# A change to a kernel

A Trainium2 kernel in raw Bass. Each change is traced through the code before it is run; then its result is given, and at the end why.

## The inputs

From the reference program:

~~~python
kernel_name = 'mk_adaln_ffn_d1_seqx_r4_50c2d7'
_drawn_inputs = setup_inputs
def setup_inputs(seed: int=0):
    np.random.seed(seed)
    _w = jnp.asarray
    def _rec_inputs():
        import jax
        import jax.numpy as jnp
        _rk = jax.random.key(seed)
        x = -1.394e-06 + 0.9999 * jax.random.normal(jax.random.fold_in(_rk, 1), (16, 256, 512), jnp.float32)
        _lenS = 256 - jax.random.randint(jax.random.fold_in(_rk, 7), (16,), 0, max(1, 256 // 4) + 1, jnp.int32)
        _lenS2 = 256 - jax.random.randint(jax.random.fold_in(_rk, 8), (16,), 0, max(1, 256 // 4) + 1, jnp.int32)
        cond_2048 = -0.00499425 + 1.0058 * jax.random.normal(jax.random.fold_in(_rk, 11), (16, 512), jnp.float32)
        return (x, cond_2048)
    x, cond_2048 = _rec_inputs()
    def _L0_cond_setup():
        import jax, jax.numpy as jnp
        import numpy as np
        B, T, D = (16, 128, 512)
        key = jax.random.key(seed)
        k0, k1, k2, k3 = jax.random.split(key, 4)
        scale = 1.0 / np.sqrt(D)
        return {'initial_state': jax.random.normal(k0, (B, D), jnp.float32), 'inputs': jax.random.normal(k1, (B, T, D), jnp.float32), 'W_ih': jax.random.normal(k2, (D, 3 * D), jnp.float32) * scale, 'W_hh': jax.random.normal(k3, (D, 3 * D), jnp.float32) * scale, 'b_ih': jnp.zeros((3 * D,), jnp.float32), 'b_hh': jnp.zeros((3 * D,), jnp.float32)}
    _L0_cond_all = _L0_cond_setup()
    _L0_cond_in = {k: v for k, v in _L0_cond_all.items() if k in ('W_ih', 'W_hh', 'b_ih', 'b_hh')}
    del _L0_cond_all
    def _L0_ffn_setup():
        import jax, jax.numpy as jnp
        import numpy as np
        NUM_EXPERTS = 16
        C = 1.0
        key = jax.random.key(seed)
        k1, k2, k3 = jax.random.split(key, 3)
        b, s, h = (4, 512, 512)
        return {'x': jax.random.normal(k1, (b, s, h), dtype=jnp.float32), 'router_w': jax.random.normal(k2, (h, NUM_EXPERTS), dtype=jnp.float32) * 0.02, 'router_b': jnp.zeros((NUM_EXPERTS,), dtype=jnp.float32), 'expert_w': jax.random.normal(k3, (h, h), dtype=jnp.float32) * 0.02, 'expert_b': jnp.zeros((h,), dtype=jnp.float32)}
    _L0_ffn_all = _L0_ffn_setup()
    _L0_ffn_in = {k: v for k, v in _L0_ffn_all.items() if k in ('router_w', 'router_b', 'expert_w', 'expert_b')}
    del _L0_ffn_all
    return {'x': x, 'cond_2048': cond_2048, 'L0_cond_W_ih': _L0_cond_in['W_ih'], 'L0_cond_W_hh': _L0_cond_in['W_hh'], 'L0_cond_b_ih': _L0_cond_in['b_ih'], 'L0_cond_b_hh': _L0_cond_in['b_hh'], 'L0_ffn_router_w': _L0_ffn_in['router_w'], 'L0_ffn_router_b': _L0_ffn_in['router_b'], 'L0_ffn_expert_w': _L0_ffn_in['expert_w'], 'L0_ffn_expert_b': _L0_ffn_in['expert_b']}
def setup_inputs(seed=0):
    import zlib
    import numpy as np
    out = dict(_drawn_inputs(seed))
    spreads = {'L0_cond_b_ih': (0.0, 0.8),
     'L0_cond_b_hh': (0.0, 0.8),
     'L0_ffn_router_b': (0.0, 0.8),
     'L0_ffn_expert_b': (0.0, 0.718)}
    factors = {'cond_2048': 8.0, 'L0_cond_W_hh': 4.561, 'L0_ffn_router_w': 3.627}
    for name, (base, spread) in spreads.items():
        noise = np.random.default_rng([zlib.crc32(name.encode()), seed]).standard_normal(out[name].shape)
        drawn = base * np.exp(spread * noise) if base else spread * noise
        out[name] = jnp.asarray(drawn.astype(out[name].dtype))
    for name, factor in factors.items():
        out[name] = (out[name] * factor).astype(out[name].dtype)
    return out
~~~

## The kernel

This version passes the check below. Parts that the changes do not touch are left out, as marked.

~~~python
import concourse.bass as bass
from concourse import mybir
from contextlib import ExitStack
def gru_expert_choice_kernel(nc, x, cond, w_ih, w_hh, b_ih, b_hh, router_w, router_b, expert_w, expert_b, out):
    F32, F16, BF16, U16 = mybir.dt.float32, mybir.dt.float16, mybir.dt.bfloat16, mybir.dt.uint16
    ALU = mybir.AluOpType
    ACT = mybir.ActivationFunctionType
    AX = mybir.AxisListType
    B, T, D = x.shape
    NE = router_w.shape[1]
    P = 128
    Q = 32
    J = P // Q
    K = D // P
    KH = K // 2
    G = 3
    S = Q // B
    TT = P // B
    NT = T // TT
    NB = T // S
    CAP = (B * T) // NE
    NG = 4
    NI = P // NE
    QUAD = 4
    SEG = B * NG
    HC = KH * Q
    IN, R_, Z_, HN = 0, HC, 2 * HC, 3 * HC
    GC = 4 * HC
    PAIRS = 3
    GROUP = 2 * S
    GROUPS = T // GROUP
    UPPER_ROUNDS, LOWER_ROUNDS = 14 // 2, 16 // 2
    XS = 16
    SOFT_AT, EXP_AT = [4, 5, 6, 12, 13, 14, 15], 7
    PAD = P
    IN_LOOP = 12
    UNITS = K * 4
    FIRST = 18
    PORTIONS = [4, 3, 3, 3, 3]
    TURN = GROUP * len(PORTIONS)
    BANKS = 6
    LAST_UNITS, SOFTMAX_UNITS, ROUND_UNITS, SHORT_UNITS = [3, 6, 6, 6], 20, 10, 4
    EVACUATED = 9
    IN_PSUM = IN_LOOP + EVACUATED
    PSUM_PLACES = [0, 1, 2, 3, 4, 9, 14, 18, 22, 27, 31]
    stored_tiles, psum_tiles = iter(range(IN_PSUM)), iter(range(IN_PSUM, NT))
    OUT_ORDER = [next(psum_tiles if i in PSUM_PLACES else stored_tiles) for i in range(NT)]
    FFN_LOADS = (3 + NI + K) * 16
    X_DMAS = J * S * 16
    x_blocks = x.rearrange("b (n r j) (k i c) -> n i r b (j k) c", j=J, r=S, k=K, i=J)
    x_rows = x.rearrange("b (n t) d -> n b t d", t=TT)
    out_rows = out.rearrange("b (n t) d -> n b t d", t=TT)
    ctx = ExitStack()
    with ctx:
        def sb(name, shape, dt=F32):
            return ctx.enter_context(nc.sbuf_tensor(name, shape, dt))
        def pb(name, shape):
            return ctx.enter_context(nc.psum_tensor(name, shape, F32))
        def sem(name):
            return ctx.enter_context(nc.semaphore(name))
        whh = sb("whh", [P, K, G, D])
        wih = sb("wih", [P, K, 1 + G, D])
        we = sb("we", [P, K, D])
        wr = sb("wr", [P, 2, K, Q])
        be = sb("be", [P, D])
        br = sb("br", [P, 1])
        bias = sb("bias", [P, 2, GC])
        zeros = sb("zeros", [P, SEG])
        zeros16 = sb("zeros16", [P, D], BF16)
# ... lines 70 to 76 left out
        tok = sb("tok", [P, PAD + NT * D])
# ... lines 78 to 85 left out
        new_n = [sb(f"new_n{a}", [P, KH, B]) for a in range(2)]
        def tile(n):
            return tok[:, PAD + n * D:PAD + (n + 1) * D]
        x_first = tile(NT - 2)
# ... lines 90 to 94 left out
        xs = sb("xs", [P, XS, D])
        def xs_tile(n):
            late = n - XS
            if late < 0:
                return xs[:, n, :]
            if late < K * G:
                return whh[:, late // G, late % G, :]
            return w_sums[:, :, :, :, :].rearrange("p s k g c -> p (s k g c)")[:, (late - K * G) * D:(late - K * G + 1) * D]
# ... lines 103 to 113 left out
        before = sb("before", [P, P], F16)
# ... lines 115 to 129 left out
        R = sb("R", [P, SEG], F16)
# ... lines 131 to 134 left out
        weight = sb("weight", [P, NG, NI])
# ... lines 136 to 142 left out
        weight_ps = gates[1][1][:, 2 * SEG:2 * SEG + NG * NI]
        def bank(n):
            return ffn_ps if n < IN_LOOP else ffn_ring[(n - IN_LOOP) % BANKS]
        wih_loaded = [sem(f"wih_loaded{kc}") for kc in range(K)]
# ... lines 147 to 176 left out
        p1_copied = sem("p1_copied")
        p6_done = sem("p6_done")
        p6_copied = sem("p6_copied")
        p5_done = sem("p5_done")
        p5_taken = sem("p5_taken")
        p5_added = sem("p5_added")
        p7_done = sem("p7_done")
        p7_taken = sem("p7_taken")
        p7_added = sem("p7_added")
        gh_done = [sem(f"gh_done{a}") for a in range(2)]
        th_ready = [sem(f"th_ready{a}") for a in range(2)]
        u_ready = [sem(f"u_ready{a}") for a in range(2)]
        v_ready = [sem(f"v_ready{a}") for a in range(2)]
        n_ready = [sem(f"n_ready{a}") for a in range(2)]
        zT_ready = [sem(f"zT_ready{a}") for a in range(2)]
        nT_ready = [sem(f"nT_ready{a}") for a in range(2)]
        new_n_ready = [sem(f"new_n_ready{a}") for a in range(2)]
        h_ready = [sem(f"h_ready{a}") for a in range(2)]
        half_h_ready = sem("half_h_ready")
        ffn_preset = sem("ffn_preset")
        ffn_done = sem("ffn_done")
        ffn_stored = sem("ffn_stored")
        log_done = sem("log_done")
        soft = sem("soft")
        log_taken = sem("log_taken")
        soft_exp = sem("soft_exp")
        shifted = sem("shifted")
        cand_ready = sem("cand_ready")
        cnt_own = sem("cnt_own")
        cnt_all = sem("cnt_all")
        thr_moved = sem("thr_moved")
        thr_turned = sem("thr_turned")
        key_ready = sem("key_ready")
        cnt_act = sem("cnt_act")
        reached_ready = sem("reached_ready")
        R_ready = sem("R_ready")
        R_summed = sem("R_summed")
        chosen_ready = sem("chosen_ready")
        weight_done = sem("weight_done")
        xs_loaded = [sem(f"xs_loaded{p}") for p in range(4)]
        out_ready = sem("out_ready")
        stored = sem("stored")
        ctx.enter_context(nc.allow_low_precision(reason="whole numbers of at most D, exact in float16"))
        block = ctx.enter_context(nc.Block())
        @block.sync
        def _(sp):
            def load_x(n):
                for i in range(J):
                    for r in range(S):
                        rows = slice(Q * i + B * r, Q * i + B * (r + 1))
                        sp.dma_start(x_in[rows, n % 2, :].rearrange("p (jk c) -> p jk c", c=Q),
                                     x_blocks[n, i, r]).then_inc(x_loaded[n % 2], 16)
            sp.dma_start(x_first, x_rows[0]).then_inc(first_loaded, 16)
            for kc in range(K):
                sp.dma_start(wih[:, kc, 1:, :].rearrange("p g d -> p (g d)"),
                             w_ih[kc * P:(kc + 1) * P, :]).then_inc(wih_loaded[kc], 16)
            for kc in range(K):
                sp.dma_start(whh[:, kc, :, :].rearrange("p g d -> p (g d)"),
                             w_hh[kc * P:(kc + 1) * P, :]).then_inc(whh_loaded[kc], 16)
            sp.wait_ge(whh_loaded[K - 1], 16)
            load_x(1)
            sp.wait_ge(start_zeroed, 2)
            for hi in range(2):
                sp.dma_start(wr[:, hi, :, hi * NE:(hi + 1) * NE],
                             router_w.rearrange("(k p) e -> p k e", p=P)).then_inc(ffn_w_loaded, 16)
            for i in range(NI):
                sp.dma_start(br[i * NE:(i + 1) * NE, :],
                             router_b.rearrange("(e o) -> e o", o=1)).then_inc(ffn_w_loaded, 16)
            sp.dma_start(be[:, :], expert_b.partition_broadcast(P)).then_inc(ffn_w_loaded, 16)
            def load_xs(n):
                sp.dma_start(xs_tile(n), x_rows[n]).then_inc(xs_loaded[n // 8], 16)
            for n in range(2, NT):
                if n >= 3:
                    sp.wait_ge(xT_ready, (n - 1) * K)
                load_x(n)
                if n == 2:
                    for k in range(K):
                        sp.wait_ge(h_ready[1], 4 + k)
                        sp.dma_start(we[:, k, :], expert_w[k * P:(k + 1) * P, :]).then_inc(ffn_w_loaded, 16)
                if n - 2 < XS:
                    load_xs(n - 2)
            sp.wait_ge(gh_done[1], T)
            for n in range(XS, NT):
                if n > XS:
                    sp.wait_ge(cnt_all, n - XS)
                load_xs(n)
            for i in range(0, NT, 2):
                sp.wait_ge(out_ready, i + 1)
                sp.dma_start(out_rows[OUT_ORDER[i]], tile(OUT_ORDER[i])).then_inc(stored, 16)
            sp.wait_ge(stored, NT * 16)
        @block.gpsimd
        def _(pool):
            step = 0
            def then_step(ins):
                nonlocal step
                step += 1
                ins.then_inc(masks_step, 1)
                pool.wait_ge(masks_step, step)
            def fill(out_, columns, p):
                return nc.gpsimd.affine_select(out=out_, in_=out_, pattern=[*[[0, c] for c in columns], [-1, NE]],
                                               compare_op=ALU.not_equal, fill=1.0, base=-p, channel_multiplier=1)
            nc.gpsimd.memset(ones, 1.0).then_inc(ones_ready, 1)
            then_step(nc.gpsimd.memset(ident, 0.0))
            nc.gpsimd.affine_select(out=ident, in_=ident, pattern=[[-1, P]], compare_op=ALU.not_equal, fill=1.0, base=0,
                                    channel_multiplier=1).then_inc(ident_ready, 1)
            nc.gpsimd.memset(tok[:, 0:PAD], 0.0).then_inc(pad_cleared, 1)
            then_step(nc.gpsimd.memset(same_expert[:, :], 0.0))
            then_step(nc.gpsimd.memset(before[:, :], 0.0))
            then_step(nc.gpsimd.memset(group_of[:, :], 1.0))
            for i in range(NI):
                then_step(fill(same_expert[:, :], [NI], NE * i))
            by_group = before[:, :].rearrange("p (j h e) -> p j h e", j=J, h=2)
            for j in range(J):
                for hi in range(2):
                    p = Q * j + NE * hi
                    if j + 1 < J:
                        then_step(fill(by_group[:, j + 1:, hi, :], [J - 1 - j], p))
                    if hi == 0:
                        then_step(fill(by_group[:, :, 1, :], [J], p))
            then_step(nc.gpsimd.affine_select(out=group_of[:, :], in_=group_of[:, :], pattern=[[-NE, NI]],
                                              compare_op=ALU.is_ge, fill=0.0, base=0, channel_multiplier=1))
            nc.gpsimd.affine_select(out=group_of[:, :], in_=group_of[:, :], pattern=[[NE, NI]], compare_op=ALU.is_ge,
                                    fill=0.0, base=NE - 1, channel_multiplier=-1).then_inc(masks_ready, 1)
        @block.scalar
        def _(act):
            act.dma_start(bih[:, 0, :], b_ih.rearrange("(o g c) -> o g c", o=1, g=G)[:, 2]).then_inc(b_loaded, 16)
            act.dma_start(bih[:, 1:, :], b_ih.rearrange("(o g c) -> o g c", o=1, g=G)[:, 0:2]).then_inc(b_loaded, 16)
            act.dma_start(bhh, b_hh.rearrange("(o g c) -> o g c", o=1, g=G)).then_inc(b_loaded, 16)
            act.dma_start(h0, cond).then_inc(h0_loaded, 16)
            act.wait_ge(start_zeroed, 1)
            nc.scalar.activation(warm[:, 1:2], warm[:, 0:1], ACT.Tanh)
            def preset_bank(ps, a):
                return nc.scalar.activation(ps[:, 0:GC], bias[:, a, :], ACT.Copy)
            def preset_hn(ps, a):
                return nc.scalar.activation(ps[:, HN:GC], bias[:, a, HN:GC], ACT.Copy)
            def begin_group(g):
                preset_hn(gates[2 * g % PAIRS][1], 1)
                preset_bank(gates[2 * g % PAIRS][0], 0).then_inc(first_preset, 1)
            def copy_p1(g):
                act.wait_ge(p1_done, g)
                first, second = gates[2 * g % PAIRS]
                nc.scalar.activation(second[:, IN:HN], first[:, IN:HN], ACT.Copy).then_inc(p1_copied, 1)
            def copy_p6(g):
                third, fourth = gates[(2 * g + 1) % PAIRS]
                if g == 1:
                    act.wait_ge(bias_turned, 1)
                preset_bank(fourth, 1).then_inc(fourth_preset, 1)
                preset_hn(third, 0)
                act.wait_ge(p6_done, g)
                nc.scalar.activation(third[:, IN:HN], gates[2 * g % PAIRS][1][:, IN:HN], ACT.Copy).then_inc(p6_copied, 1)
            def take_p5(g):
                act.wait_ge(p5_done, g)
                nc.scalar.activation(p5[:, :], gates[(2 * g + 1) % PAIRS][1][:, IN:HN], ACT.Copy).then_inc(p5_taken, 1)
            def take_p7(g):
                act.wait_ge(p7_done, g)
                nc.scalar.activation(p7[:, :], gates[(2 * g + 1) % PAIRS][0][:, IN:HN], ACT.Copy).then_inc(p7_taken, 1)
            def tanh_rz(t, a):
                act.wait_ge(gh_done[a], t + 1)
                nc.scalar.activation(th[a][:, :, :].rearrange("p g c -> p (g c)"), gates[t // S % PAIRS][a][:, R_:HN], ACT.Tanh,
                                     scale=0.5).then_inc(th_ready[a], 1)
            def tanh_n(t, a):
                act.wait_ge(v_ready[a], t + 1)
                nc.scalar.activation(n_t[a][:, :], v[a][:, :], ACT.Tanh).then_inc(n_ready[a], 1)
            def preset_ffn(n):
                earlier = [m for m in range(min(n, IN_PSUM)) if bank(m) is bank(n)]
                if earlier:
                    act.wait_ge(ffn_stored, earlier[-1] + 1)
                nc.scalar.activation(bank(n)[:, :], be[:, :], ACT.Copy).then_inc(ffn_preset, 1)
            def store_ffn(n):
                act.wait_ge(ffn_done, n + 1)
                act.wait_ge(log_done, n // QUAD + 1)
                nc.scalar.activation(tile(n), bank(n)[:, :], ACT.Copy).then_inc(ffn_stored, 1)
            def exp_scores(g):
                act.wait_ge(shifted, g + 1)
                nc.scalar.activation(scores, scores, ACT.Exp).then_inc(soft_exp, 1)
            act.wait_ge(bias_summed, 1)
            for a in range(2):
                nc.scalar.activation(bias[:, a, :], gates[0][a][:, 0:GC], ACT.Copy).then_inc(bias_ready, 1)
            act.wait_ge(bias_ready, 2)
            for a in range(2):
                preset_bank(gates[1][a], a).then_inc(preset[a], 1)
            act.wait_ge(h0_ready, 1)
            begin_group(1)
            for t in range(T):
# ... lines 361 to 377 left out
                if t == FIRST - GROUP:
                    act.wait_ge(ffn_w_loaded, FFN_LOADS)
                    preset_ffn(0)
                n, portion = divmod(t - FIRST + GROUP, TURN)
# ... lines 382 to 389 left out
                    preset_ffn(IN_LOOP + 3)
                    store_ffn(IN_LOOP - 1)
                    preset_ffn(IN_LOOP + 4)
            preset_ffn(IN_LOOP + 5)
            exp_scores(NG - 1)
            def count_third(r, key):
                act.wait_ge(cand_ready, r)
                nc.scalar.activation(junk[2], key, ACT.Sign, bias=cand[:, 2:3],
                                     accum_out=cnt[:, 2:3]).then_inc(cnt_act, 1)
            for r in range(1, UPPER_ROUNDS + LOWER_ROUNDS + 1):
                if r == 1 or r == UPPER_ROUNDS + 1:
                    act.wait_ge(key_ready, NG if r == 1 else NG + 1)
                count_third(r, upper if r <= UPPER_ROUNDS else lower)
                if r % 2:
                    store_ffn(IN_LOOP + r // 2)
                else:
                    preset_ffn(IN_LOOP + BANKS + r // 2 - 1)
            preset_ffn(IN_LOOP + EVACUATED + BANKS - 2)
            store_ffn(IN_PSUM - 1)
            preset_ffn(IN_PSUM + BANKS - 1)
            for i in range(NT):
                if OUT_ORDER[i] >= IN_PSUM and OUT_ORDER[i] + BANKS < NT:
                    act.wait_ge(out_ready, i + 1)
                    preset_ffn(OUT_ORDER[i] + BANKS)
                if i % 2:
                    act.wait_ge(out_ready, i + 1)
                    act.dma_start(out_rows[OUT_ORDER[i]], tile(OUT_ORDER[i])).then_inc(stored, 16)
        @block.tensor
        def _(pe):
            def by_tile(w, kc, a):
                return w[:, kc, 0:G, a * HC * J:(a + 1) * HC * J].rearrange("p g (k j c) -> p j g k c", j=J, c=Q)
            def project(q, a, kc):
                for j in range(J):
                    mm = nc.tensor.matmul(gates[q][a][Q * j:Q * (j + 1), IN:HN].rearrange("b (g k c) -> b g k c", g=G, k=KH),
                                          xT[:, 0, kc, Q * q:Q * (q + 1)], by_tile(wih, kc, a)[:, j],
                                          start=False, stop=(kc == K - 1), skip_group_check=True)
                return mm
            def product(ps, rows, columns):
                for k in range(KH):
                    for j in range(J):
                        mm = nc.tensor.matmul(ps[Q * j:Q * (j + 1), IN:HN].rearrange("b (g k c) -> b g k c", g=G, k=KH),
                                              rows(k), columns(k, j), start=False, stop=(k == KH - 1), skip_group_check=True)
                return mm
            def part(half, a):
                return lambda k, j: by_tile(wih, half * KH + k, a)[:, j]
            def t3(k, j):
                return wih[:, 0:G, G, k * HC * J:(k + 1) * HC * J].rearrange("p g (k j c) -> p j g k c", j=J, c=Q)[:, j]
            def w_sum(i):
                return lambda k, j: w_sums[:, i, k, :, :].rearrange("p g (k j c) -> p j g k c", j=J, c=Q)[:, j]
            def x_part(g, block, half):
                n, first = g // 2, (g % 2 * 2 + block) * Q
                return lambda k: xT[:, n % 2, half * KH + k, first:first + Q]
            def x_sum(g, i):
                return lambda k: xS[:, g // 2 % 2, i - 1, k, g % 2, :]
# ... lines 444 to 472 left out
            def recurrent(t, a, kc):
# ... lines 474 to 480 left out
                for j in range(J):
                    mm = nc.tensor.matmul(gates[t // S % PAIRS][a][Q * j:Q * j + rows, R_:GC].rearrange("b (g k c) -> b g k c", g=G, k=KH),
                                          columns, by_tile(whh, kc, a)[:, j],
                                          start=False, stop=(kc == K - 1), skip_group_check=True)
                if kc == K - 1:
                    mm.then_inc(gh_done[a], 1)
            def step(t):
                if t:
                    pe.wait_ge(h_ready[0], t)
                else:
                    pe.wait_ge(h0_ready, 1)
                if t == 0:
                    for kc in range(K):
                        pe.wait_ge(whh_loaded[kc], 16)
                        for a in range(2):
                            recurrent(t, a, kc)
                    return
                for kc in range(KH):
                    recurrent(t, 0, kc)
                if t % S == 1:
                    pe.wait_ge(v_ready[1], t)
                recurrent(t, 1, 0)
                pe.wait_ge(h_ready[1], t)
                for kc in range(KH, K):
                    recurrent(t, 0, kc)
                for kc in range(1, K):
                    recurrent(t, 1, kc)
            unit = 0
            def expert(units, widest=1):
                nonlocal unit
                last = min(unit + units, NT * UNITS)
                while unit < last:
                    n, kc, quarter = unit // UNITS, unit % UNITS // 4, unit % 4
                    width = widest if quarter == 0 and unit + widest <= last else 1
                    unit += width
                    cols = slice(quarter * P, (quarter + width) * P)
                    if kc == 0 and quarter == 0:
                        pe.wait_ge(ffn_preset, n + 1)
                    for j in range(J):
                        mm = nc.tensor.matmul(bank(n)[Q * j:Q * (j + 1), cols], tile(n)[:, kc * P + Q * j:kc * P + Q * (j + 1)],
                                              we[:, kc, cols], start=False, stop=(kc == K - 1), skip_group_check=True)
                    if kc == K - 1 and quarter + width == 4:
                        mm.then_inc(ffn_done, 1)
            def router(quad):
                g, hi = quad // 2, quad % 2
                if hi == 0 and g:
                    pe.wait_ge(log_taken, g)
                for kc in range(K):
                    if quad == NT // QUAD - 1 and kc % KH == 0:
                        pe.wait_ge(h_ready[kc // KH], T)
                    for j in range(J):
                        mm = nc.tensor.matmul(log_ps[Q * j:Q * (j + 1), g, :], wr[:, hi, kc, :],
                                              tile(quad * QUAD + j)[:, kc * P:(kc + 1) * P],
                                              start=False, stop=(kc == K - 1), skip_group_check=True)
                mm.then_inc(log_done, 1)
            def set_bits(ps):
                for j in range(J):
                    mm = nc.tensor.matmul(ps[Q * j:Q * (j + 1), :], zeros16[:, 0:Q], zeros16[:, :], start=True, stop=True,
                                          skip_group_check=True)
                return mm
            pe.wait_ge(zeros16_ready, 1)
            for ps in (ffn_ps, gates[2][0], gates[0][0], gates[0][1], gates[1][0], gates[1][1], gates[2][1],
                       log_ps[:, :, :].rearrange("p g c -> p (g c)")):
                set_bits(ps)
            pe.wait_ge(ident_ready, 1)
            pe.wait_ge(first_loaded, 16)
            for k in range(K):
                mm = nc.tensor.matmul(ffn_ps[:, k * P:(k + 1) * P], x_first[:, k * P:(k + 1) * P], ident,
                                      start=False, stop=True, skip_group_check=True)
            mm.then_inc(x_first_turned, 1)
            pe.wait_ge(h0_loaded, 16)
            for k in range(K):
                mm = nc.tensor.matmul(gates[2][0][:, k * B:(k + 1) * B], h0[:, k * P:(k + 1) * P], ident[0:B, 0:B],
                                      start=False, stop=True, skip_group_check=True)
            mm.then_inc(h0_turned, 1)
            pe.wait_ge(ones_ready, 1)
            pe.wait_ge(b_loaded, 3 * 16)
            for a in range(2):
                for b, first in ((bih, IN), (bhh, R_)):
                    for j in range(J):
                        mm = nc.tensor.matmul(gates[0][a][Q * j:Q * (j + 1), first:first + G * HC]
                                              .rearrange("b (g k c) -> b g k c", g=G, k=KH), ones,
                                              b[:, :, a * HC * J:(a + 1) * HC * J].rearrange("p g (k j c) -> p j g k c", j=J, c=Q)[:, j],
                                              start=False, stop=(b is bhh), skip_group_check=True)
            mm.then_inc(bias_summed, 1)
            pe.wait_ge(xT_ready, K)
            for q in range(2):
                for a in range(2):
                    pe.wait_ge(bias_ready if q == 0 else preset[a], a + 1 if q == 0 else 1)
                for kc in range(K):
                    pe.wait_ge(wih_turned, kc + 1)
                    for a in range(2):
                        mm = project(q, a, kc)
                    if q == 1 and kc == KH - 1:
                        mm.then_inc(plain_used, 1)
            pe.wait_ge(pad_cleared, 1)
            for t in range(T):
# ... lines 578 to 592 left out
            def sum_counts(own, third=None):
                if third is not None:
                    pe.wait_ge(cnt_act, third)
                pe.wait_ge(cnt_own, own)
                c = 1 if third is None else 3
                nc.tensor.matmul(cnt_ps[:, 0:c], same_expert[:, :], cnt[:, 0:c],
                                 start=True, stop=True).then_inc(cnt_all, 1)
            pe.wait_ge(masks_ready, 1)
            for r in range(1, UPPER_ROUNDS + 1):
                sum_counts(r, r)
                expert(ROUND_UNITS if r < UPPER_ROUNDS else SHORT_UNITS)
            sum_counts(UPPER_ROUNDS + 1)
            expert(ROUND_UNITS)
            for r in range(UPPER_ROUNDS + 2, UPPER_ROUNDS + LOWER_ROUNDS + 2):
                sum_counts(r, r - 1)
                expert(ROUND_UNITS if r < UPPER_ROUNDS + LOWER_ROUNDS + 1 else SHORT_UNITS)
            sum_counts(UPPER_ROUNDS + LOWER_ROUNDS + 2)
            expert(SHORT_UNITS)
            pe.wait_ge(R_ready, 1)
            nc.tensor.matmul(R_total_ps, same_expert[:, :], R[:, :], start=True, stop=True)
            nc.tensor.matmul(R_before_ps, before[:, :], R[:, :], start=True, stop=True).then_inc(R_summed, 1)
            expert(ROUND_UNITS + SHORT_UNITS)
            for g in range(NG):
                pe.wait_ge(chosen_ready, g + 1)
                mm = nc.tensor.matmul(weight_ps[:, g * NI:(g + 1) * NI], chosen[:, g * P:(g + 1) * P],
                                      group_of[:, :], start=True, stop=True, skip_group_check=True)
            mm.then_inc(weight_done, 1)
            expert(NT * UNITS, widest=4)
        @block.vector
        def _(dve):
            V = nc.vector
            V.memset(zeros16[:, :], 0.0).then_inc(zeros16_ready, 1)
            V.memset(warm[:, :], 0.0).then_inc(start_zeroed, 1)
            V.memset(wr[:, :, :, :], 0.0).then_inc(start_zeroed, 1)
            V.memset(zeros[:, :], 0.0)
            def turn_x(n, k):
                if k == 0:
                    dve.wait_ge(x_loaded[n % 2], (n + 1) // 2 * X_DMAS)
                V.transpose(xT[:, n % 2, k, :].rearrange("p (r j b) -> p j r b", r=S, j=J),
                            x_in[:, n % 2, :].rearrange("p (j k c) -> p k j c", j=J, k=K)[:, k]).then_inc(xT_ready, 1)
            def sum_x(n, i):
                by_part = xT[:, n % 2, :, :].rearrange("p (half k) (g block q) -> p half block k g q", half=2, g=2, block=2)
                a11, a21, a12, a22 = (by_part[:, half, block] for half in range(2) for block in range(2))
                s1, s2 = (xS[:, n % 2, c] for c in range(2))
                in0, in1, op = {1: (a21, a22, ALU.add), 2: (s1, a11, ALU.subtract), 3: (a11, a21, ALU.subtract),
                                4: (a12, s2, ALU.subtract)}[i]
                if i == 1:
                    dve.wait_ge(xT_ready, (n + 1) * K)
                if i == 2 or i == 4:
                    dve.wait_ge(xS_ready, n * 4 + i // 2)
                V.tensor_tensor(xS[:, n % 2, i - 1], in0, in1, op).then_inc(xS_ready, 1)
            def add_p5(g):
                dve.wait_ge(p5_taken, g)
                second = gates[2 * g % PAIRS][1]
                V.tensor_tensor(second[:, IN:HN], second[:, IN:HN], p5[:, :], ALU.add).then_inc(p5_added, 1)
            def add_p7(g):
                dve.wait_ge(p7_taken, g)
                fourth = gates[(2 * g + 1) % PAIRS][1]
                V.tensor_tensor(fourth[:, IN:HN], fourth[:, IN:HN], p7[:, :], ALU.add).then_inc(p7_added, 1)
            dve.wait_ge(x_first_turned, 1)
            for k in range(K):
# ... lines 654 to 657 left out
            dve.wait_ge(h0_ready, 1)
            V.tensor_scalar(half_h[:, :, :], h0_t.rearrange("p (k b) -> p k b", k=K), 0.5, None, ALU.mult).then_inc(half_h_ready, 1)
            for kc in range(K):
                dve.wait_ge(wih_loaded[kc], 16)
# ... lines 662 to 669 left out
            dve.wait_ge(w_summed, 1)
            V.tensor_tensor(w_sums[:, 0], T3, b11, ALU.add).then_inc(w_summed, 1)
            dve.wait_ge(w_summed, 2)
            V.tensor_tensor(w_sums[:, 1], b21, w_sums[:, 0], ALU.subtract).then_inc(w_summed, 1)
# ... lines 674 to 679 left out
            def step(t):
# ... lines 681 to 685 left out
                def take_r(a):
                    dve.wait_ge(th_ready[a], t + 1)
                    V.scalar_tensor_tensor(u[a][:, :], th[a][:, 0, :], 1.0, ps[a][:, HN:GC], ALU.add, ALU.mult).then_inc(u_ready[a], 1)
                def add_in(a):
                    dve.wait_ge(u_ready[a], t + 1)
                    V.scalar_tensor_tensor(v[a][:, :], u[a][:, :], 0.5, ps[a][:, IN:R_], ALU.mult, ALU.add).then_inc(v_ready[a], 1)
                def turn_z(a):
                    V.transpose(zT[a][:, :, :].rearrange("p k q -> p (k q)"), th[a][:, 1, :]).then_inc(zT_ready[a], 1)
                def take_z(a):
                    dve.wait_ge(zT_ready[a], t + 1)
                    dve.wait_ge(half_h_ready, t + 1)
                    V.scalar_tensor_tensor(z_h[a][:, :, :], zT[a][:, :, rows], 1.0, half_h[:, chunks[a], :], ALU.add, ALU.mult)
                def turn_n(a):
                    dve.wait_ge(n_ready[a], t + 1)
                    V.transpose(nT[a][:, :, :].rearrange("p k q -> p (k q)"), n_t[a][:, :]).then_inc(nT_ready[a], 1)
                def take_n(a):
                    dve.wait_ge(nT_ready[a], t + 1)
                    V.scalar_tensor_tensor(new_n[a][:, :, :], zT[a][:, :, rows], 1.0, nT[a][:, :, rows],
                                           ALU.subtract, ALU.mult).then_inc(new_n_ready[a], 1)
                def new_state(a):
                    dve.wait_ge(new_n_ready[a], t + 1)
                    V.scalar_tensor_tensor(by_chunk[:, chunks[a]], new_n[a][:, :, :], -0.5, z_h[a][:, :, :],
                                           ALU.mult, ALU.add).then_inc(h_ready[a], 1)
                take_r(0)
                add_in(0)
# ... lines 711 to 723 left out
                if t + 1 < T:
                    V.tensor_scalar(half_h[:, :, :], by_chunk, 0.5, None, ALU.mult).then_inc(half_h_ready, 1)
            chain = 0
            def mark(ins):
                nonlocal chain
                chain += 1
                ins.then_inc(soft, 1)
                return chain
            def link(ins):
                mark(ins)
                dve.wait_ge(soft, chain)
            def soften(g, i):
                cols = slice(g * P, (g + 1) * P)
                def by_row(of):
                    return of[:, :].unsqueeze(2).broadcast_to([P, P // NE, NE])
# ... lines 739 to 755 left out
                if i == 6:
                    link(V.transpose(Sc[:, cols], by_token_scores[:, :]))
                    V.tensor_copy(upper[:, cols], S_halves[:, cols, 1]).then_inc(key_ready, 1)
            S_halves = Sc.bitcast(U16).rearrange("p (n two) -> p n two", two=2)
            def start_search(thr_part, rounds):
                V.memset(thr_part[:, :], 0.0)
                for c in range(3):
                    unit = float(1 << 2 * rounds - 2)
                    V.memset(steps[:, 0, c:c + 1], (unit, 2 * unit, -3 * unit)[c])
                    V.memset(steps[:, 0, 3 + c:4 + c], (unit, unit, -unit)[c])
                    last = V.memset(cand[:, c:c + 1], (unit, 2 * unit, 0.5 - 3 * unit)[c])
                last.then_inc(cand_ready, 1)
            V.memset(target[:, 0:2], float(CAP))
            V.memset(target[:, 2:3], float(2 * CAP - B * T))
            start_search(thr_upper, UPPER_ROUNDS)
            for t in range(T):
                n, tt = t // TT, t % TT
                step(t)
                if t == 2 * TT:
                    dve.wait_ge(ffn_w_loaded, FFN_LOADS)
                    V.tensor_scalar(log_ps[:, :, :], log_ps[:, :, :], br[:, 0:1], None, ALU.add).then_inc(log_biased, 1)
                at = tt - 2 if n == 0 else tt
                if n + 1 < NT and 0 <= at < 2:
# ... lines 779 to 793 left out
            for i in range(len(SOFT_AT)):
                soften(NG - 1, i)
            dve.wait_ge(key_ready, NG)
            def count(key):
                for c in range(2):
                    last = V.tensor_scalar(junk[c], key, cand[:, c:c + 1], None, ALU.is_ge, ALU.add,
                                           accum_out=cnt[:, c:c + 1])
                last.then_inc(cnt_own, 1)
            def prepare(thr_part, new, moved):
                V.tensor_scalar(thr_away[:, :], thr_part[:, :], -1.0, 0.5, ALU.mult, ALU.add).then_inc(thr_turned, 1)
                V.tensor_scalar(steps[:, 1 - new, :], steps[:, new, :], 0.25, None, ALU.mult)
                V.scalar_tensor_tensor(base[:, 0:2], steps[:, new, 0:2], 0.25, thr_part[:, :].broadcast_to([P, 2]),
                                       ALU.mult, ALU.add)
                dve.wait_ge(thr_turned, moved + 1)
                V.scalar_tensor_tensor(base[:, 2:3], steps[:, new, 2:3], 0.25, thr_away[:, :], ALU.mult, ALU.add)
            def reach(r, moved):
                dve.wait_ge(cnt_all, r)
                V.scalar_tensor_tensor(reached[:, :], cnt_ps[:, 0:3], 1.0, target[:, :], ALU.mult, ALU.is_ge,
                                       accum_out=n_reached[:, :]).then_inc(reached_ready, 1)
                dve.wait_ge(reached_ready, moved + 1)
            def move(out_, thr_part, last_steps):
                V.scalar_tensor_tensor(out_, steps[:, last_steps, 3:4], n_reached[:, :], thr_part[:, :],
                                       ALU.mult, ALU.add).then_inc(thr_moved, 1)
            def refine(r, moved, thr_part, key, new, turned):
                reach(r, moved)
                V.scalar_tensor_tensor(cand[:, :], steps[:, 1 - new, 3:6], n_reached[:, :],
                                       base[:, :], ALU.mult, ALU.add).then_inc(cand_ready, 1)
                move(thr_part[:, :], thr_part, 1 - new)
                dve.wait_ge(cand_ready, moved + 2)
                count(key)
                dve.wait_ge(thr_moved, moved + 1)
                prepare(thr_part, new, turned)
# ... lines 826 to 841 left out
            V.tensor_scalar(target[:, 2:3], cnt_ps[:, 0:1], -2.0, float(2 * CAP - B * T), ALU.mult, ALU.add)
            dve.wait_ge(key_ready, NG + 1)
            count(lower)
            prepare(thr_lower, 0, UPPER_ROUNDS)
            LOW = UPPER_ROUNDS + 2
# ... lines 847 to 849 left out
            ALL_ROUNDS = UPPER_ROUNDS + LOWER_ROUNDS
# ... lines 851 to 855 left out
            S_by_token = Sc.rearrange("p (g b t) -> p b g t", g=NG, b=B)
            V.tensor_scalar(above, Sc, thr[:, :], None, ALU.is_gt, ALU.add, accum_out=cnt[:, 0:1]).then_inc(cnt_own, 1)
            link(V.tensor_scalar(tie.rearrange(by_token, b=B, g=NG), S_by_token, thr[:, :], None, ALU.is_equal))
            V.tensor_reduce(R[:, :], tie.rearrange("p (s t) -> p s t", s=SEG), AX.X, ALU.add).then_inc(R_ready, 1)
            prefix_set = mark(V.tensor_tensor_scan(prefix, tie, zeros16[:, :], 0.0, ALU.add, ALU.add))
            dve.wait_ge(cnt_all, ALL_ROUNDS + 2)
            V.tensor_scalar(need[:, :], cnt_ps[:, 0:1], -1.0, float(CAP), ALU.mult, ALU.add)
            dve.wait_ge(R_ready, 1)
            dve.wait_ge(R_summed, 1)
            others_set = mark(V.tensor_tensor(others[:, :], R_total_ps, R[:, :], ALU.subtract))
            dve.wait_ge(soft, prefix_set)
            mark(V.tensor_tensor(rank, prefix, tie, ALU.mult))
            dve.wait_ge(soft, others_set)
            scan_set = mark(V.tensor_tensor_scan(scan_b[:, :], others[:, :], zeros[:, :], 0.0, ALU.add, ALU.add))
            mark(V.scalar_tensor_tensor(above, Sc, thr[:, :], Sc, ALU.is_ge, ALU.mult))
            dve.wait_ge(soft, scan_set)
            link(V.tensor_tensor(offset[:, :], scan_b[:, :], others[:, :], ALU.subtract))
            link(V.scalar_tensor_tensor(offset[:, :], offset[:, :], need[:, :], R_before_ps,
                                        ALU.subtract, ALU.add))
            link(V.tensor_scalar(fit[:, :], offset[:, :], -1.0, 0.0, ALU.mult, ALU.max))
            link(V.tensor_tensor(prefix.rearrange("p (s t) -> p s t", s=SEG), rank.rearrange("p (s t) -> p s t", s=SEG),
                                 fit[:, :].unsqueeze(2).broadcast_to([P, SEG, TT]), ALU.is_le))
            fits = prefix.rearrange("p (b g t) -> p g b t", b=B, g=NG)
            for g in range(NG):
                cols = slice(g * P, (g + 1) * P)
                V.tensor_tensor(chosen[:, cols].rearrange("p (b t) -> p b t", b=B),
                                above[:, cols].rearrange("p (b t) -> p b t", b=B), fits[:, g],
                                ALU.mult).then_inc(chosen_ready, 1)
            dve.wait_ge(weight_done, 1)
            link(V.tensor_copy(weight[:, :, :], weight_ps.rearrange("p (g i) -> p g i", g=NG)))
            for p in range(4):
                dve.wait_ge(xs_loaded[p], 8 * 16)
            for n in OUT_ORDER:
                if n < IN_PSUM:
                    dve.wait_ge(ffn_stored, n + 1)
                else:
                    dve.wait_ge(ffn_done, n + 1)
                g, i = n // 8, 2 * (n % QUAD) + n // QUAD % 2
                V.scalar_tensor_tensor(tile(n), tile(n) if n < IN_PSUM else bank(n)[:, :], weight[:, g, i:i + 1],
                                       xs_tile(n),
                                       ALU.mult, ALU.add).then_inc(out_ready, 1)
_INS = ["x", "cond_2048", "L0_cond_W_ih", "L0_cond_W_hh", "L0_cond_b_ih", "L0_cond_b_hh", "L0_ffn_router_w",
        "L0_ffn_router_b", "L0_ffn_expert_w", "L0_ffn_expert_b"]
def kernel(**inputs):
    import numpy as _np
    import concourse.bacc as _bacc
    from concourse import mybir as _mybir
    from concourse.bass_utils import run_bass_kernel_spmd as _run
    nc = _bacc.Bacc("TRN2", target_bir_lowering=False, num_devices=1)
    arrays, args = {}, []
    for name in _INS:
        a = _np.ascontiguousarray(inputs[name])
        arrays[f"in_{name}"] = a
        args.append(nc.dram_tensor(f"in_{name}", a.shape, _mybir.dt.from_np(a.dtype), kind="ExternalInput").ap())
    shape = inputs["x"].shape
    args.append(nc.dram_tensor("out", shape, _mybir.dt.from_np(_np.dtype("float32")), kind="ExternalOutput").ap())
    gru_expert_choice_kernel(nc, *args)
    r = _run(nc, [arrays], core_ids=[0])
    return r.results[0]["out"]
~~~

## The check

Each version is built for the chip and then run in the instruction-level simulator with its race detector on. The run must end, and the outputs must be finite and agree with the reference within bounds. A version can fail by a data race, a semaphore race, a deadlock, NaN or inf, wrong values, a read of memory that it has not written, or a refusal by the build. The simulator fills memory that was never written with NaN and refuses most reads of bytes that still belong to an earlier tile.

## Change 1, to the kernel above

~~~diff
--- before.py
+++ after.py
@@ -45,6 +45,7 @@
     PSUM_PLACES = [0, 1, 2, 3, 4, 9, 14, 18, 22, 27, 31]
     stored_tiles, psum_tiles = iter(range(IN_PSUM)), iter(range(IN_PSUM, NT))
     OUT_ORDER = [next(psum_tiles if i in PSUM_PLACES else stored_tiles) for i in range(NT)]
+    HALVES = [slice(0, D // 2), slice(D // 2, D)]
     FFN_LOADS = (3 + NI + K) * 16
     X_DMAS = J * S * 16
     x_blocks = x.rearrange("b (n r j) (k i c) -> n i r b (j k) c", j=J, r=S, k=K, i=J)
@@ -195,6 +196,7 @@
         half_h_ready = sem("half_h_ready")
         ffn_preset = sem("ffn_preset")
         ffn_done = sem("ffn_done")
+        last_done = sem("last_done")
         ffn_stored = sem("ffn_stored")
         log_done = sem("log_done")
         soft = sem("soft")
@@ -263,7 +265,9 @@
             for i in range(0, NT, 2):
                 sp.wait_ge(out_ready, i + 1)
                 sp.dma_start(out_rows[OUT_ORDER[i]], tile(OUT_ORDER[i])).then_inc(stored, 16)
-            sp.wait_ge(stored, NT * 16)
+            sp.wait_ge(out_ready, NT + 1)
+            sp.dma_start(out_rows[NT - 1][:, :, HALVES[1]], tile(NT - 1)[:, HALVES[1]]).then_inc(stored, 16)
+            sp.wait_ge(stored, (NT + 1) * 16)
         @block.gpsimd
         def _(pool):
             step = 0
@@ -408,12 +412,13 @@
             store_ffn(IN_PSUM - 1)
             preset_ffn(IN_PSUM + BANKS - 1)
             for i in range(NT):
-                if OUT_ORDER[i] >= IN_PSUM and OUT_ORDER[i] + BANKS < NT:
+                if OUT_ORDER[i] >= IN_PSUM and OUT_ORDER[i] + BANKS < NT + 1:
                     act.wait_ge(out_ready, i + 1)
                     preset_ffn(OUT_ORDER[i] + BANKS)
                 if i % 2:
                     act.wait_ge(out_ready, i + 1)
-                    act.dma_start(out_rows[OUT_ORDER[i]], tile(OUT_ORDER[i])).then_inc(stored, 16)
+                    cols = HALVES[0] if i == NT - 1 else slice(0, D)
+                    act.dma_start(out_rows[OUT_ORDER[i]][:, :, cols], tile(OUT_ORDER[i])[:, cols]).then_inc(stored, 16)
         @block.tensor
         def _(pe):
             def by_tile(w, kc, a):
@@ -508,7 +513,7 @@
             unit = 0
             def expert(units, widest=1):
                 nonlocal unit
-                last = min(unit + units, NT * UNITS)
+                last = min(unit + units, (NT - 1) * UNITS)
                 while unit < last:
                     n, kc, quarter = unit // UNITS, unit % UNITS // 4, unit % 4
                     width = widest if quarter == 0 and unit + widest <= last else 1
@@ -521,6 +526,15 @@
                                               we[:, kc, cols], start=False, stop=(kc == K - 1), skip_group_check=True)
                     if kc == K - 1 and quarter + width == 4:
                         mm.then_inc(ffn_done, 1)
+            def last_tile():
+                n = NT - 1
+                for half, cols in enumerate(HALVES):
+                    pe.wait_ge(ffn_preset, n + half + 1)
+                    for kc in range(K):
+                        for j in range(J):
+                            mm = nc.tensor.matmul(bank(n + half)[Q * j:Q * (j + 1), cols], tile(n)[:, kc * P + Q * j:kc * P + Q * (j + 1)],
+                                                  we[:, kc, cols], start=False, stop=(kc == K - 1), skip_group_check=True)
+                    mm.then_inc(last_done, 1)
             def router(quad):
                 g, hi = quad // 2, quad % 2
                 if hi == 0 and g:
@@ -618,6 +632,7 @@
                                       group_of[:, :], start=True, stop=True, skip_group_check=True)
             mm.then_inc(weight_done, 1)
             expert(NT * UNITS, widest=4)
+            last_tile()
         @block.vector
         def _(dve):
             V = nc.vector
@@ -885,7 +900,7 @@
             link(V.tensor_copy(weight[:, :, :], weight_ps.rearrange("p (g i) -> p g i", g=NG)))
             for p in range(4):
                 dve.wait_ge(xs_loaded[p], 8 * 16)
-            for n in OUT_ORDER:
+            for n in OUT_ORDER[:NT - 1]:
                 if n < IN_PSUM:
                     dve.wait_ge(ffn_stored, n + 1)
                 else:
@@ -894,6 +909,10 @@
                 V.scalar_tensor_tensor(tile(n), tile(n) if n < IN_PSUM else bank(n)[:, :], weight[:, g, i:i + 1],
                                        xs_tile(n),
                                        ALU.mult, ALU.add).then_inc(out_ready, 1)
+            for half, cols in enumerate(HALVES):
+                dve.wait_ge(last_done, half + 1)
+                V.scalar_tensor_tensor(tile(NT - 1)[:, cols], bank(NT - 1 + half)[:, cols], weight[:, NG - 1, NI - 1:NI],
+                                       xs_tile(NT - 1)[:, cols], ALU.mult, ALU.add).then_inc(out_ready, 1)
 _INS = ["x", "cond_2048", "L0_cond_W_ih", "L0_cond_W_hh", "L0_cond_b_ih", "L0_cond_b_hh", "L0_ffn_router_w",
         "L0_ffn_router_b", "L0_ffn_expert_w", "L0_ffn_expert_b"]
 def kernel(**inputs):
~~~

### Trace

1. The hunks, in order.
 - `HALVES`: slices 0:256 and 256:512.
 - A new semaphore, `last_done`.
 - SP tail: waits `out_ready` at NT + 1 = 33, stores columns 256:512 of `tile(31)`, then waits `stored` at 33 * 16.
 - ACT tail: the preset condition becomes `OUT_ORDER[i] + BANKS < NT + 1`; the i = 31 store covers only `HALVES[0]`.
 - PE: `expert` stops at `(NT - 1) * UNITS` = 496.
 - PE: a new `last_tile()` writes `bank(31)[:, 0:256]` and `bank(32)[:, 256:512]`, reading `tile(31)` and `we`.
 - PE: `last_tile()` is called after the final `expert`.
 - DVE: the main output loop runs over `OUT_ORDER[:31]`.
 - DVE: two half-width `scalar_tensor_tensor` instructions write `tile(31)[:, cols]`.

2. Constants. NT = 32, IN_PSUM = 12 + 9 = 21, BANKS = 6, UNITS = 16. The eleven `PSUM_PLACES` receive tiles 21 to 31: places 0 to 4 hold 21 to 25, place 9 holds 26, then 14, 18, 22 and 27 hold 27 to 30, and place 31 holds 31. So `OUT_ORDER[31]` = 31, and dropping the last entry drops exactly tile 31.

3. Does `bank(32)` get its preset, with a matching count? Presets 0 to 26 precede the ACT tail loop: the rounds end with 24, then come `preset_ffn(25)` and `preset_ffn(26)`. In the tail, tiles 21 to 25 give presets 27 to 31 at i = 0 to 4. Tile 26 at i = 9 now satisfies 32 < 33 and gives preset 32, the thirty-third increment. `pe.wait_ge(ffn_preset, n + half + 1)` asks for 32 and then 33, so the counts agree.

4. Is bank 32 free when preset? (32 - 12) % 6 = 2, the ring bank of tiles 14, 20 and 26. `preset_ffn(32)` finds 20 as the last earlier stored tile and waits `ffn_stored` at 21. For tile 26 the line before it is `act.wait_ge(out_ready, i + 1)`, here 10, which DVE gives after its tenth output instruction, the one reading `bank(26)`. That closes the reuse. Tile 31 uses ring bank 1, a different bank, so DVE reading half 0 does not meet PE writing half 1 in PSUM.

5. Can the tail hang? PE needs `ffn_preset` 33, which needs `out_ready` 10, which needs tile 26 and the stored tiles before it. PE finished tile 26 before `last_tile`. DVE then needs `last_done` 1 and 2, both incremented by PE without waiting for DVE's last outputs. ACT at i = 31 waits `out_ready` 32, the first half; SP waits 33, the second. The stores are 16 from SP's loop, 16 from ACT and one more from SP: 33 DMAs, matching `(NT + 1) * 16`. No cycle appears.

6. `ffn_done`: with `last` at 496, tile 30 is the last to increment it, to 31. DVE's largest wait is n + 1 = 31 for tile 30, and `store_ffn` asks at most 21. At 496 the four-wide width ends exactly on a tile boundary. These waits are met.

7. Operands of the new DVE pair. For n = 31 the old formula gives g = 3 and i = 2 * 3 + 7 % 2 = 7, which is `weight[:, NG - 1, NI - 1:NI]`. One tensor comes from PSUM, `xs_tile(31)` from SBUF, and the weight is a pointer scalar. `xs_loaded[3]` was waited for before the loop. The halved DMA slices each move 128 rows of 256 values, with the DRAM side 16 by 8 by 256. No fault here.

8. Where does the output go, and who still reads there? DVE writes `tile(NT - 1)[:, cols]`. That is the same `tok` region that `last_tile` uses as its stationary operand: `tile(n)[:, kc * P + Q * j:kc * P + Q * (j + 1)]`. Run over kc = 0 to 3 and j = 0 to 3, those reads cover columns 0 to 511 of tile 31, and they do so in each half, because `cols` selects only the columns of `we` and of the bank.

9. The order between the two. Half 0: PE reads all 512 columns, writes `bank(31)[:, 0:256]`, and the last matmul increments `last_done` to 1. PE proceeds to half 1, waits only for `ffn_preset` 33, and issues sixteen matmuls; those with kc = 0 and 1 read `tile(31)[:, 0:256]` on all 128 partitions. DVE, at half = 0, waits `last_done` at 1 and writes `tile(31)[:, 0:256]`. The write and those reads touch the same bytes.

10. Does any line close it? The candidate is a DVE wait implying that half 1 was finished: only `dve.wait_ge(last_done, half + 1)` stands there, and with half = 0 it asks for 1. The second increment is awaited only after the first write has been issued. In the other direction, PE has no wait on `out_ready`. `ffn_preset` 33 may have arrived long before, from `out_ready` 10, and orders nothing with the thirty-second output. The Trainium skill's overview page says the engines are independent and that unsynced concurrent access to the same memory is a real hazard. In the old code the single `ffn_done` wait came after every matmul that read the tile; splitting it removed that order for the first half.

11. The second DVE write, columns 256:512, waits `last_done` 2, given by the last matmul of half 1. The skill's TensorE page states that matmuls complete in program order, so that write is safe. The router also reads tile 31, but its result had to pass through scores and selection before `weight_done`. The SP and ACT stores read halves that were already written. The definitions of `ffn_ring` and the gate banks are left out; nothing in the verdict rests on them.

12. Weighing. Presets, counts, bank reuse and store totals agree. The unordered pair is DVE's first-half write to `tile(31)[:, 0:256]` against the PE half-1 stationary reads of kc = 0 and 1. It exists on every schedule, since no semaphore links the two. If the write landed early, the second half of tile 31 would also come out wrong, but the race is met first. The forecast is that the race detector reports a data race on `tok`.

Verdict before the run: it fails with a data race (chance of passing: 3 in 100).

### Result

The version failed with a data race.

~~~text
RaceCondition: Single-core race (core 0)
WRITE(tok) without proper synchronization with prior op READ(tok) which is PE instruction #13704, but this WRITE is only synchronized with PE instructions through #13703.
Prior Instruction I-18568 :  PE Matmult wait:S[ffn_preset]>=33 out=[dt.float32@gates00_set+256:[[512, 32], [1, 256]]] in=[dt.float32@we_set+256:[[2048, 128], [1, 256]], dt.float32@tok_set+16000:[[16512, 128], [1, 32]]] start_tensor_calc=False stop_tensor_calc=False tile_size=(128, 32) tile_position=(0, 0) 
Current Instruction I-27257 : DVE TensorScalarPtr wait:S[last_done]>=1 out=[dt.float32@tok_set+16000:[[16512, 128], [1, 256]]] in=[dt.float32@gates21_set:[[512, 128], [1, 256]], dt.float32@weight_set+31:[[32, 128], [1, 1]], dt.float32@w_sums_set+1536:[[3072, 128], [1, 256]]] op0=AluOpType.mult reverse0=False op1=AluOpType.add reverse1=False apply_transpose=False is_tensor_scalar_addr=False is_scalar_tensor_tensor=True is_tensor_tensor_scan=False negate_second_output=False  update:S[out_ready]++1
~~~

## Trying a fix

Step 9 found it: PE #13704, waiting `ffn_preset` 33, reads `tok_set+16000`; DVE I-27257, waiting `last_done` 1, writes there, ordered only through #13703. Writing and storing both halves in `xs_tile(NT - 1)` keeps the early first half without touching PE's operand.

~~~diff
--- before.py
+++ after.py
@@ -267,5 +267,5 @@
                 sp.dma_start(out_rows[OUT_ORDER[i]], tile(OUT_ORDER[i])).then_inc(stored, 16)
             sp.wait_ge(out_ready, NT + 1)
-            sp.dma_start(out_rows[NT - 1][:, :, HALVES[1]], tile(NT - 1)[:, HALVES[1]]).then_inc(stored, 16)
+            sp.dma_start(out_rows[NT - 1][:, :, HALVES[1]], xs_tile(NT - 1)[:, HALVES[1]]).then_inc(stored, 16)
             sp.wait_ge(stored, (NT + 1) * 16)
         @block.gpsimd
@@ -419,5 +419,6 @@
                     act.wait_ge(out_ready, i + 1)
                     cols = HALVES[0] if i == NT - 1 else slice(0, D)
-                    act.dma_start(out_rows[OUT_ORDER[i]][:, :, cols], tile(OUT_ORDER[i])[:, cols]).then_inc(stored, 16)
+                    source = xs_tile(OUT_ORDER[i]) if i == NT - 1 else tile(OUT_ORDER[i])
+                    act.dma_start(out_rows[OUT_ORDER[i]][:, :, cols], source[:, cols]).then_inc(stored, 16)
         @block.tensor
         def _(pe):
@@ -912,5 +913,5 @@
             for half, cols in enumerate(HALVES):
                 dve.wait_ge(last_done, half + 1)
-                V.scalar_tensor_tensor(tile(NT - 1)[:, cols], bank(NT - 1 + half)[:, cols], weight[:, NG - 1, NI - 1:NI],
+                V.scalar_tensor_tensor(xs_tile(NT - 1)[:, cols], bank(NT - 1 + half)[:, cols], weight[:, NG - 1, NI - 1:NI],
                                        xs_tile(NT - 1)[:, cols], ALU.mult, ALU.add).then_inc(out_ready, 1)
 _INS = ["x", "cond_2048", "L0_cond_W_ih", "L0_cond_W_hh", "L0_cond_b_ih", "L0_cond_b_hh", "L0_ffn_router_w",
~~~

No late instruction writes `tile(31)` now, so both PE halves may read it freely. DVE works in place on `xs_tile(31)`, whose load it awaited through `xs_loaded[3]`; the halves are disjoint columns, and each store waits for its own `out_ready` count. No count or space changes. The remaining risk is a fault the race hid, in the half-width stores or the reused bank 32; both look sound. Chance of passing: 91 in 100.

The patched version passed the check.

The pass confirms that, with the last output written over `xs_tile(31)`, no race, wrong value or store miscount remains in the simulator; the patched version was not run on a chip. The patch cures the fault: no late write to `tile(31)` is left, no wait was added, and PE's second half may still overlap DVE's first. It gives up only the residual copy in `xs_tile(31)`, which no later printed line needs.

## Why change 1 failed

An operand may be overwritten only after its last reader has finished, and a semaphore raised between two readers covers only the first. The Trainium skill's overview page gives the ground: engines are independent, and unsynced access to the same memory is a real hazard. Before the change, `ffn_done` rose once per tile, with the tile's last matmul, and for tile 31 DVE waited for that count. A chip could give wrong values in the second half of tile 31 whenever the write beats those reads (not run).

The trace in hindsight. Steps 8 to 10 decided it, and they hold. Recounted and right: preset 32 as the thirty-third increment, `out_ready` 10 for tile 26, 33 stores, `last` = 496 and weight column 31. Step 11's remark on the router passes through left-out score lines, and step 4's distinct banks rest on the left-out `ffn_ring`; the message settles the latter with `gates21_set` for half 0 and `gates00_set` for half 1. The patched version keeps the presets, counts and store totals and passes the check, which closes those doubts for the simulator.

To carry over. When a completion signal is split so that a consumer may start on part of a result, list what the remaining producer instructions still read. An output written over their input needs the last read of the bytes that it overwrites finished, not only the matmuls of its own half.
